# A change to a kernel

A Trainium2 kernel in raw Bass. Each change is traced through the code before it is run; then its result is given, and at the end why.

## The inputs

From the reference program:

~~~python
kernel_name = 'mk_perceiver_d4_seqx_r8_e424c1'
~~~

The reference program's inputs, by name, type and shape:

~~~text
x: float32 [2, 128, 256]
ctx_2048: float32 [2, 2048, 256]
mask_BxS2_ik0: int32 [2, 2048]
mask_Bx1xSxS_fk0: float32 [2, 1, 128, 128]
mask_BxS2_ff1: float32 [2, 2048]
L0_xattn_Wq: float32 [256, 256]
L0_xattn_Wg: float32 [256, 256]
L0_xattn_bg: float32 [256]
L0_xattn_Wkv: float32 [512, 256]
L0_xattn_Wo: float32 [256, 256]
L0_attn_Wq: float32 [256, 256]
L0_attn_bq: float32 [256]
L0_attn_Wk: float32 [256, 256]
L0_attn_bk: float32 [256]
L0_attn_Wv: float32 [256, 256]
L0_attn_bv: float32 [256]
L0_attn_Wo: float32 [256, 256]
L0_attn_bo: float32 [256]
L0_ffn_W1: float32 [1024, 256]
L0_ffn_W2: float32 [256, 1024]
L0_ffn_W3: float32 [1024, 256]
L1_xattn_Wq: float32 [256, 256]
L1_xattn_bq: float32 [256]
L1_xattn_Wk: float32 [256, 256]
L1_xattn_bk: float32 [256]
L1_xattn_Wv: float32 [256, 256]
L1_xattn_bv: float32 [256]
L1_xattn_Wo: float32 [256, 256]
L1_xattn_bo: float32 [256]
L1_xattn_ln_gamma: float32 [256]
L1_xattn_ln_beta: float32 [256]
L1_xattn_residual_scale: float32 []
L1_attn_w_qkv: float32 [256, 6144]
L1_attn_w_o: float32 [2048, 256]
L1_ffn_weight: float32 [256, 256]
L1_ffn_norm_weight: float32 [256]
L2_xattn_Wq: float32 [256, 256]
L2_xattn_Wk: float32 [256, 256]
L2_xattn_Wv: float32 [256, 256]
L2_xattn_Wo: float32 [256, 256]
L2_xattn_gate: float32 [1, 32, 1, 1]
L2_attn_wq_a: float32 [256, 64]
L2_attn_q_a_norm_w: float32 [64]
L2_attn_wq_b: float32 [64, 2048]
L2_attn_wkv_a: float32 [256, 128]
L2_attn_kv_a_norm_w: float32 [64]
L2_attn_wkv_b: float32 [64, 2048]
L2_attn_wo: float32 [1024, 256]
L2_ffn_W_up: float32 [1024, 256]
L2_ffn_b_up: float32 [1024]
L2_ffn_W_down: float32 [128, 1024]
L2_ffn_b_down: float32 [128]
L2_ffn_W_q: float32 [1024, 128]
L2_ffn_keys: float32 [8, 45, 2, 64]
L2_ffn_down_embed: float32 [2048, 128]
L2_ffn_up_embed: float32 [2048, 256]
L3_xattn_Wq: float32 [256, 256]
L3_xattn_bq: float32 [256]
L3_xattn_Wk: float32 [256, 256]
L3_xattn_bk: float32 [256]
L3_xattn_Wv: float32 [256, 256]
L3_xattn_bv: float32 [256]
L3_xattn_Wqf: float32 [64, 16]
L3_xattn_Wkf: float32 [64, 16]
L3_xattn_Wo: float32 [256, 256]
L3_xattn_bo: float32 [256]
L3_attn_Wq: float32 [256, 256]
L3_attn_Wk: float32 [256, 256]
L3_attn_Wv: float32 [256, 256]
L3_attn_Wo: float32 [256, 256]
L3_ffn_gate_w: float32 [256, 64]
L3_ffn_bias: float32 [64]
L3_ffn_w_gate: float32 [64, 256, 96]
L3_ffn_w_up: float32 [64, 256, 96]
L3_ffn_w_down: float32 [64, 96, 256]
L3_ffn_ws_gate: float32 [256, 96]
L3_ffn_ws_up: float32 [256, 96]
L3_ffn_ws_down: float32 [96, 256]
~~~

## The kernel

This version passes the check below. Parts that the changes do not touch are left out, as marked.

~~~python
from contextlib import ExitStack
import numpy as np
import concourse.bass as bass
from concourse import mybir
ALU = mybir.AluOpType
ACT = mybir.ActivationFunctionType
AX = mybir.AxisListType.X
F32 = mybir.dt.float32
BF16 = mybir.dt.bfloat16
I32 = mybir.dt.int32
U32 = mybir.dt.uint32
P = 128
B = 2
D = 256
KC = D // P
T = B * P
S2 = 2048
NT = S2 // P
# ... lines 19 to 93 left out
    def __init__(self, widths):
        self.at, n = {}, 0
        for name, w in widths:
            self.at[name] = (n, w)
            n += w
        self.n = n
# ... lines 100 to 103 left out
    def __init__(self, env, name):
        self.env, self.nc, self.name = env, env.nc, name
        self.stack, self.sems = ExitStack(), []
        self.n = env.layers_begun
        env.layers_begun += 1
    def sb(self, name, shape, dt=F32):
        return self.stack.enter_context(self.nc.sbuf_tensor(f"{self.name}_{name}", shape, dt))
    def bank(self, name):
        return self.stack.enter_context(self.nc.psum_tensor(f"{self.name}_bank_{name}", [P, 512], F32))
    def banks(self, name, n):
        return self.stack.enter_context(self.nc.psum_tensor(f"{self.name}_banks_{name}", [P, n * 512], F32))
    def sem(self, name):
        s = self.nc.alloc_semaphore(f"{self.name}_{name}")
        self.sems.append(s)
        return s
# ... lines 119 to 129 left out
    def close(self):
        self.stack.close()
        self.env.previous_sems = self.sems
class Chain:
    def __init__(self, eng, sem):
        self.eng, self.sem, self.n = eng, sem, 0
# ... lines 136 to 140 left out
    def __init__(self, L, name, n=B):
        self.L, self.n = L, n
        self.sum, self.out = L.sb(f"{name}_plus_eps", [P, n]), L.sb(f"{name}_inv_sqrt", [P, n])
        self.s_sum, self.s_out = L.sem(f"{name}_plus_eps_ready"), L.sem(f"{name}_inv_sqrt_ready")
# ... lines 145 to 152 left out
    def __init__(self, L, bank):
        self.L, self.bank = L, bank
        self.xn = L.sb("xn", [P, B, D])
        self.xT = L.sb("xT", [P, KC, T])
        self.stats = L.sb("ln_stats", [P, B, 6])
        self.mv = L.sb("ln_mv", [P, B, 2])
        self.rstd = InvSqrt(L, "ln_var")
        self.s_norm = L.sem("normed")
        self.s_turn = L.sem("xn_turned")
        self.s_xT = L.sem("xT_ready")
# ... lines 163 to 176 left out
    def tensor(self, pe, idle=0):
        idle_products(self.L, self.bank, idle)
        turn(self.L, pe, self.bank, self.xn, self.s_norm, B, self.s_turn)
# ... lines 180 to 195 left out
class Tail:
    def __init__(self, L, y, bank_t, bank_o, wo, bias=None, ys=B):
        self.L, self.y, self.bank_t, self.bank_o, self.wo, self.bias, self.ys = L, y, bank_t, bank_o, wo, bias, ys
        self.yT = L.sb("yT", [P, KC, T])
        self.s_y = L.sem("y_ready")
        self.s_turn = L.sem("y_turned")
        self.s_yT = L.sem("yT_ready")
        self.s_out = L.sem("out_ready")
    def tensor(self, pe):
        nc = self.L.nc
        turn(self.L, pe, self.bank_t, self.y, self.s_y, self.ys, self.s_turn)
        idle_products(self.L, self.bank_o, 3)
        pe.wait_ge(self.s_yT, 1)
        for b in range(B):
            for k in range(KC):
                i = nc.tensor.matmul(self.bank_o[:, b * D:(b + 1) * D], self.yT[:, k, b * P:(b + 1) * P],
                                     self.wo[:, k * D:(k + 1) * D], start=(k == 0), stop=(k == KC - 1))
        i.then_inc(self.s_out, 1)
    def scalar(self, act):
        act.wait_ge(self.s_turn, 1)
        self.L.nc.scalar.activation(self.yT[:, :, :].rearrange("p k t -> p (k t)"), self.bank_t[:, :],
# ... lines 217 to 227 stand in the diff
        for k in range(KC):
            i = L.nc.tensor.matmul(bank[:, m * cols:(m + 1) * cols], w[:, k, m * P:(m + 1) * P], xT[:, k, :],
                                   start=(k == 0), stop=(k == KC - 1))
    return i
def project(L, bank, w, xT):
# ... lines 233 to 238 left out
class LinearRead:
    VW = P + 1
    def __init__(self, L, banks, qf, y, ys_scale=None):
        self.L, self.banks, self.qf, self.y = L, banks, qf, y
        self.kvd = L.sb("kv_blocks", [P, B, KC, P + 8])
        self.ksum = L.sb("k_sum", [P, B, KC, 1])
        self.z = L.sb("z", [P, B, D // 16])
        self.s_kvd, self.s_att = L.sem("kv_blocks_ready"), L.sem("attended")
    def blocks(self, dve, chain, b):
        nc, const = self.L.nc, self.L.env.const
# ... lines 249 to 254 left out
            i = nc.vector.tensor_scalar(self.kvd[:, b, c, P:P + 8], const("head16"), self.ksum[:, b, c, :], None, ALU.mult)
        i.then_inc(self.s_kvd, 1)
    def tensor(self, pe):
        for b in range(B):
            pe.wait_ge(self.s_kvd, b + 1)
            for c in range(KC):
                i = self.L.nc.tensor.matmul(self.banks[b][:, c * (P + 8):(c + 1) * (P + 8)],
                                            self.qf[:, c, b * P:(b + 1) * P], self.kvd[:, b, c, :], start=True, stop=True)
            i.then_inc(self.s_att, 1)
# ... lines 264 to 274 left out
L0X = Fields([("Wk", KC * D), ("Wq", KC * D), ("Wg", KC * D), ("Wv", KC * D), ("Wo", KC * D), ("bg", D)])
def pack_L0X(i):
    wk, wv = np.split(i["L0_xattn_Wkv"].T, 2, 1)
# ... lines 278 to 280 left out
def layer_L0X(env):
    L = Layer(env, "L0X")
# ... lines 283 to 285 left out
    wk, wv = (w(n).rearrange("p (k n) -> p k n", k=KC) for n in ("Wk", "Wv"))
    VW = LinearRead.VW
    bank_x, bank_q, bank_g = L.bank("xT"), L.bank("q_and_summary1"), L.bank("g_and_summary0")
    bank_k = [L.bank(f"k{j}") for j in range(3)]
    bank_m = [L.bank(f"moments{b}") for b in range(B)]
    bank_s = [bank_g, bank_q]
    head = Head(L, bank_x)
# ... lines 293 to 296 left out
    NB = 3
# ... lines 298 to 303 left out
    read = LinearRead(L, bank_s, qf, y)
    s_chain = L.sem("dve_chain")
    s_q, s_g, s_qmin, s_qexp, s_gt, s_gp, s_qf = (L.sem(n) for n in (
        "q_done", "g_done", "qmin_ready", "qexp_ready", "gate_tanh", "gpre_ready", "q_features"))
    s_k, s_kmin, s_kexp, s_kf, s_ks = (L.sem(n) for n in ("k_done", "kmin_ready", "kexp_ready", "k_features", "k_summed"))
# ... lines 309 to 313 left out
    env.prefetch(L, "L0A")
    block = env.block
    @block.sync
    def _(sp):
        L.begin(sp)
        for j in range(B * 4):
            sp.dma_start(tokens[:, j, :, :].rearrange("p t d -> p (t d)"), env.dram["L0X_tokens"][j]).then_inc(s_tok[j], 16)
# ... lines 321 to 326 stand in the diff
        def keys(i):
            b, t = pairs[i]
            if i == 0:
                pe.wait_ge(env.s_first, 32)
            else:
                env.wait_context(pe, b, 2 * t // 4 * 4)
            if i >= 3:
                pe.wait_ge(s_kf, i - 2)
            for u in range(2):
                for k in range(KC):
                    m = nc.tensor.matmul(bank_k[i % 3][:, u * D:(u + 1) * D], env.ctx(k, b, 2 * t + u), wk[:, k, :],
                                         start=(k == 0), stop=(k == KC - 1))
            m.then_inc(s_k, 1)
# ... lines 340 to 366 left out
        env.wait_weights(pe, "L0X")
        pe.wait_ge(head.s_xT, 1)
        project_T(L, bank_q, wq, head.xT).then_inc(s_q, 1)
        project(L, bank_g, wg, head.xT).then_inc(s_g, 1)
        for i in range(N):
            if i + 2 < N:
                keys(i + 2)
            moments(i)
            if i == NP + 1:
                pe.wait_ge(s_gt, 1)
                summary(0)
# ... lines 378 to 383 stand in the diff
        L.begin(pool)
        pool.wait_ge(env.s_consts, 16)
# ... lines 386 to 388 left out
    def _(act):
# ... lines 390 to 405 left out
        for i in range(1, N):
            exp_k(i)
# ... lines 408 to 413 stand in the diff
        L.begin(dve)
        chain = Chain(dve, s_chain)
        def k_min(i):
            dve.wait_ge(s_k, i + 1)
            if i >= NB:
                dve.wait_ge(s_kexp, i - NB + 1)
            nc.vector.tensor_scalar(kmin[:, i % NB, :], bank_k[i % 3][:, :], 0.0, None, ALU.min).then_inc(s_kmin, 1)
# ... lines 421 to 468 left out
L0A = Fields([("Wq", KC * D), ("Wk", KC * D), ("Wv", KC * D), ("Wo", KC * D), ("bq", KC), ("bk", D), ("bv", D), ("bo", D)])
# ... lines 470 to 472 left out
def layer_L0A(env):
    L = Layer(env, "L0A")
    nc, w = env.nc, env.weights("L0A")
    wq, wk, wv = (w(n).rearrange("p (k n) -> p k n", k=KC) for n in ("Wq", "Wk", "Wv"))
# ... lines 477 to 482 stand in the diff
    qf, kf = L.sb("q_feature", [P, KC, T]), L.sb("k_feature", [P, B, D])
    vo = L.sb("v_ones", [P, B, KC, VW])
    read = LinearRead(L, bank_s, qf, y)
    s_chain, s_q, s_k, s_v, s_kv, s_sum = (L.sem(n) for n in
                                           ("dve_chain", "q_done", "k_done", "v_done", "k_and_v_ready", "summary_done"))
# ... lines 488 to 492 left out
        env.issue_prefetch(sp)
    @block.tensor
# ... lines 495 to 501 stand in the diff
        project_T(L, bank_q, wq, head.xT).then_inc(s_q, 1)
        pe.wait_ge(s_kv, 1)
        for b in range(B):
            for c in range(KC):
# ... lines 506 to 523 stand in the diff
        chain = Chain(dve, s_chain)
        nc.vector.memset(vo[:, :, :, P:VW], 1.0)
        head.vector(dve, chain)
        dve.wait_ge(s_k, 1)
        env.wait_weights(dve, "L0A")
        chain(nc.vector.tensor_tensor(kf[:, :, :], bank_k[:, :].rearrange("p (b n) -> p b n", b=B),
                                      w("bk").unsqueeze(1).to_broadcast([P, B, D]), ALU.add))
        nc.vector.tensor_scalar(kf[:, :, :], kf[:, :, :], 0.0, env.const("decay"), ALU.max, ALU.mult)
        dve.wait_ge(s_v, 1)
# ... lines 533 to 536 left out
        dve.wait_ge(s_q, 1)
# ... lines 538 to 541 left out
        qd = qf[:, :, :].rearrange("p c (b t) -> p (c b) t", b=B)
# ... lines 543 to 551 left out
HC = HID // P
L0F = Fields([("W1", KC * HID), ("W3", KC * HID), ("W2", HC * D)])
def pack_L0F(i):
    return [tiles(i["L0_ffn_W1"].T), tiles(i["L0_ffn_W3"].T), tiles(i["L0_ffn_W2"].T)]
def layer_L0F(env):
# ... lines 557 to 565 stand in the diff
    s_chain, s_w, s_wc, s_fly, s_g, s_u, s_e, s_h, s_o = (L.sem(n) for n in (
        "dve_chain", "w2_rows_done", "w2_copied", "butterfly_step", "gate_done", "up_done", "tanh_ready", "hidden_ready", "out_done"))
    JOBS = HC // 2
    env.prefetch(L, "L1X")
# ... lines 570 to 575 left out
    def _(pe):
        L.begin(pe)
        env.wait_weights(pe, "L0F")
        for j in range(JOBS):
            if j >= 2:
                pe.wait_ge(s_wc, j - 1)
            nc.tensor.matmul(bank_w[j % 2][:, :], env.const("hadamard"), w("W2")[:, j * 512:(j + 1) * 512],
                             start=True, stop=True).then_inc(s_w, 1)
        head.tensor(pe)
        pe.wait_ge(head.s_xT, 1)
        for j in range(JOBS):
            if j >= 2:
                pe.wait_ge(s_h, j - 1)
            for wt, bank, s in ((w1, bank_g, s_g), (w3, bank_u, s_u)):
                for m in range(2):
                    for k in range(KC):
                        at = (2 * j + m) * P
# ... lines 593 to 605 stand in the diff
        head.gpsimd(pool)
        L.clear_previous(pool)
        pool.wait_ge(s_wc, JOBS)
        src, dst = wa, wb
        for n, half in enumerate((1, 2, 4)):
# ... lines 611 to 620 left out
    def _(act):
        L.begin(act)
        for j in range(JOBS):
            act.wait_ge(s_w, j + 1)
            nc.scalar.activation(wa[:, 2 * j:2 * j + 2, :].rearrange("p a d -> p (a d)"), bank_w[j % 2][:, :], ACT.Copy,
                                 scale=0.5 * HID ** -0.5).then_inc(s_wc, 1)
            if j == 1:
                head.scalar(act)
        for j in range(JOBS):
            act.wait_ge(s_g, j + 1)
# ... lines 631 to 636 stand in the diff
        chain = Chain(dve, s_chain)
        head.vector(dve, chain)
        for j in range(JOBS):
# ... lines 640 to 645 left out
        dve.wait_ge(s_o, 1)
        x = env.x[:, :, :].rearrange("p b d -> p (b d)")
        nc.vector.tensor_tensor(x, x, bank_o[:, :], ALU.add).then_inc(env.s_layer, 1)
    L.close()
L1X = Fields([("Wq", KC * D), ("Wk", KC * D), ("Wv", KC * D), ("Wo", KC * D), ("bq", KC), ("bk", KC), ("bv", D),
              ("bo", D), ("gamma", D), ("beta", D), ("rs", 1)])
def pack_L1X(i):
    p = "L1_xattn_"
# ... lines 654 to 659 stand in the diff
    wq, wk, wv = (w(n).rearrange("p (k n) -> p k n", k=KC) for n in ("Wq", "Wk", "Wv"))
    NH, HD, CLIP = 16, 16, 50.0
    VW = HD + 1
    NPAIR = 3
# ... lines 664 to 678 stand in the diff
    oT = L.sb("readT", [P, 4 * P])
    rden = L.sb("inv_den", [P, B, NH])
# ... lines 681 to 701 stand in the diff
        L.begin(sp)
        sp.dma_start(mask_i[:, :], env.dram["L1X_mask"]).then_inc(s_mask, 16)
        env.issue_prefetch(sp)
# ... lines 705 to 729 stand in the diff
                pe.wait_ge(s_cl, 2 * n - 1)
            for c in range(KC):
                for r in range(4):
                    lo, at = 32 * r, (r % 2) * 512 + c * 2 * P
                    rhs = qd[lo:lo + 32, c, b, 2 * r:2 * r + 2, :].rearrange("p h t -> p (h t)")
                    i = nc.tensor.matmul(pair_s[(2 * n + r // 2) % NPAIR][:, at:at + 2 * P],
# ... lines 736 to 738 left out
        def read(u):
            b, t, half = u // per, u % per // 2, u % 2
            pe.wait_ge(s_p, u + 1)
            if half == 0 and t % 2 == 0:
                pe.wait_ge(s_vc, b * NV + t // 2 + 1)
            if b and u == b * per:
                pe.wait_ge(s_oc, b)
            for c in range(KC):
                for j in range(4):
# ... lines 748 to 752 left out
                    if c == KC - 1:
                        i.then_inc(s_o, 1)
        def turn_read(b):
            pe.wait_ge(s_oc, b + 1)
            if b:
                pe.wait_ge(tail.s_y, b)
# ... lines 759 to 799 stand in the diff
                read(2 * n - 2)
        for u in range(HALVES - 3, HALVES):
# ... lines 802 to 804 left out
    @block.gpsimd
    def _(pool):
# ... lines 807 to 832 stand in the diff
            act.wait_ge(s_cl, u + 1)
            if u >= NP:
                act.wait_ge(s_o, 4 * (u - NP + 1))
# ... lines 836 to 842 stand in the diff
        tail.scalar(act)
    @block.vector
# ... lines 845 to 863 stand in the diff
        nc.vector.tensor_scalar(drop[:, :], keep[:, :], -1.0, CLIP, ALU.add, ALU.mult).then_inc(s_keep, 1)
        dve.wait_ge(s_q, 1)
# ... lines 866 to 880 stand in the diff
            chain(nc.vector.tensor_scalar(rden[:, b, :], o[:, :, HD], 1e-8, None, ALU.add))
            chain(nc.vector.reciprocal(rden[:, b, :], rden[:, b, :]))
            nc.vector.tensor_tensor(y[:, b, :].rearrange("p (h e) -> p h e", h=NH), o[:, :, 0:HD],
                                    rden[:, b, :].unsqueeze(2).to_broadcast([P, NH, HD]), ALU.mult).then_inc(tail.s_y, 1)
        for n in range(TILES):
            for half in range(2):
                u = 2 * n + half
                dve.wait_ge(s_s[half], 2 * (n + 1))
                if u >= NP:
                    dve.wait_ge(s_p, u - NP + 1)
# ... lines 891 to 897 stand in the diff
        chain(nc.vector.tensor_scalar(rs[:, :], w("rs"), 0.0, 0.3, ALU.max, ALU.min))
        dve.wait_ge(tail.s_out, 1)
# ... lines 900 to 918 left out
NG = 16 // HG
# ... lines 920 to 926 left out
def layer_L1A(env):
    L = Layer(env, "L1A")
    nc, w = env.nc, env.weights("L1A")
    SCALE = P ** -0.5
    bank_x, bank_o = L.bank("xT"), L.bank("out")
    bank_qk = [L.bank(f"qk{j}") for j in range(2)]
    bank_v, bank_c = L.bank("v"), (L.bank("colsum"), bank_x)
    bank_s = [L.bank(f"scores{j}") for j in range(2)]
    head = Head(L, bank_x)
# ... lines 936 to 942 left out
    s_chain, s_qk, s_qkc, s_v, s_vc, s_s, s_nm, s_e, s_pn, s_c, s_val, s_out = (L.sem(n) for n in (
# ... lines 944 to 949 left out
        at = ((part * HG + h) * KC + k) * P
# ... lines 951 to 1056 left out
        chain = Chain(dve, s_chain)
        head.vector(dve, chain)
        def copy_values(g):
            for j in range(HG // 2):
                dve.wait_ge(s_v, g * (HG // 2) + j + 1)
                nc.vector.tensor_copy(vT[:, g % 2, 2 * j:2 * j + 2, :].rearrange("p h t -> p (h t)"),
                                      bank_v[:, :]).then_inc(s_vc, 1)
# ... lines 1064 to 1100 left out
    L = Layer(env, "L1F")
    nc, w = env.nc, env.weights("L1F")
    QP, QN, EPS_SCALE = 127.0, -128.0, 1e-5
    bank_x, bank_m, bank_w, bank_o = L.bank("xT"), L.bank("max"), L.bank("wsum"), L.bank("out")
    head = Head(L, bank_x)
# ... lines 1106 to 1114 left out
    s_chain, s_wabs, s_wsum, s_ms, s_am, s_mT, s_row, s_top, s_xq, s_turn, s_xqT, s_wq, s_out = (L.sem(n) for n in (
        "dve_chain", "w_abs_ready", "w_sum_done", "mean_square_ready", "abs_max_ready", "max_turned", "row_max_ready", "max_spread",
        "x_quantised", "xq_turned", "xqT_ready", "w_quantised", "out_done"))
# ... lines 1118 to 1156 left out
        chain = Chain(dve, s_chain)
# ... lines 1158 to 1208 left out
    def __init__(self, L, width, bank_s, bank_t, bank_o, mask):
        self.L, self.w, self.HT, self.NH = L, width, P // width, D // width
        self.bank_s, self.bank_t, self.bank_o, self.mask = bank_s, bank_t, bank_o, mask
        self.per = self.NH // self.G
        self.units = B * self.per
        self.qT, self.kT = L.sb("self_qT", [P, KC, T]), L.sb("self_kT", [P, KC, T])
        self.qd = L.sb("self_q_blocks", [P, B, KC, self.HT, P])
        self.vo = L.sb("self_v_ones", [P, B, self.NH, width + 1])
        self.e, self.pT = L.sb("self_exp", [P, 3, self.G, P]), L.sb("self_probsT", [P, 2, self.G * P])
        self.mx, self.inv = L.sb("self_minus_max", [P, 3, self.G]), L.sb("self_inv_den", [P, self.NH])
        self.s_qd, self.s_qd1, self.s_s, self.s_free, self.s_d, self.s_e, self.s_t, self.s_pT, self.s_o = (L.sem(n) for n in (
            "q_blocks_ready", "q_blocks_of_1_ready", "self_scores_done", "self_scores_taken", "self_max_ready", "self_exp_ready",
            "self_turned", "self_probsT_ready", "self_read_step"))
# ... lines 1222 to 1312 left out
    wk = i["L2_xattn_Wk"]
# ... lines 1314 to 1316 left out
def layer_L2X(env):
    L = Layer(env, "L2X")
    nc, w = env.nc, env.weights("L2X")
    wq, wk, wkp, wv = (w(n).rearrange("p (k n) -> p k n", k=KC) for n in ("Wq", "Wk", "Wkp", "Wv"))
    NH, HD, NC, NG = 32, 8, 3, 4
    TRIO = 3 * P
    VW, SCALE = HD + 1, HD ** -0.5
    LOWEST = float(np.finfo(np.float32).min)
    NR = 7
    ring = [L.bank(f"ring{j}") for j in range(NR)]
    bank_o = L.bank("read")
    head = Head(L, ring[2])
# ... lines 1329 to 1333 left out
    kT = L.sb("self_kT", [P, NC, B, P])
# ... lines 1335 to 1376 left out
    before = [NG * sum(sets[:s]) for s in range(NSTG + 1)]
# ... lines 1378 to 1394 left out
    at = {}
    class Turns:
        def __init__(self):
            self.uses = []
# ... lines 1399 to 1694 left out
        chain = Chain(dve, s_chain)
# ... lines 1696 to 1819 left out
    bv = np.asarray(i[p + "bv"]).reshape(2, 2, 4, 16)
    bv = np.concatenate([bv, np.zeros((2, 2, 4, 1), bv.dtype)], 3).transpose(1, 0, 2, 3).reshape(2, 1, 8 * VW3)
    wv = i[p + "Wv"].T.reshape(D, 2, 2, 4, 16).transpose(0, 1, 3, 2, 4).reshape(D, D)
# ... lines 1823 to 1826 left out
NK, RH, TOP, EMB = 45, 8, 8, P + D
# ... lines 1828 to 1831 left out
    keys = np.zeros((P, RH, 2 * NK), np.float32)
# ... lines 1833 to 1839 left out
def layer_L2F(env):
    L = Layer(env, "L2F")
# ... lines 1842 to 1844 left out
    (bank_p0, bank_p1), (bank_x, bank_h) = ([pr[:, j * 512:(j + 1) * 512] for j in range(2)] for pr in pair)
    bank_k = L.bank("keys")
    bank_s = [L.bank(f"sim{j}") for j in range(3)]
    bank_v, bank_kv = bank_s[2], bank_s[0:2]
    bank_e1 = bank_kv[1]
    head = Head(L, bank_x)
    xn, xT = head.xn, head.xT
    NR = 4
# ... lines 1853 to 1855 left out
    JOBS = HC // 4
# ... lines 1857 to 1859 left out
    qT = [beside_gather(r, at, RH * P).rearrange("p (j t) -> p j t", j=RH) for r, at in ((2, 0), (3, 1024))]
# ... lines 1861 to 1885 left out
    M = Layer(env, "L3X")
    env.layers_begun -= 1
    w3 = env.weights("L3X")
    NH, VW, NPAIR = 16, VW3, 8
    wq3, wk3, wv3 = (w3(n).rearrange("p (k n) -> p k n", k=KC) for n in ("Wq", "Wk", "Wv"))
    mask = M.sb("mask", [P, B * NT])
    kT = M.sb("kT", [P, 2, KC, 512])
    NB = 3
    kf, vo = M.sb("k_features", [P, NB, NPAIR, 2, FD]), M.sb("v_ones", [P, NB, NH * VW])
# ... lines 1895 to 1907 left out
     s_zero, s_kvc, s_kvt, s_kvm, s_att, s_y, s_yt, s_yT, s_out, s_x0) = (M.sem(n) for n in names)
# ... lines 1909 to 1951 left out
                i = nc.tensor.matmul(bank[:, n * 2 * NK:(n + 1) * 2 * NK], qT[b][:, j, :], w("keys")[:, j * 2 * NK:(j + 1) * 2 * NK],
                                     start=True, stop=True)
# ... lines 1954 to 1997 left out
        def keys(n, c):
            b, q = divmod(n, 4)
            env.wait_context(pe, b, 4 * q)
            if n == 0 and c == 0:
                pe.wait_ge(s_pre1, 1)
            else:
                pe.wait_ge(s_kc, 2 * n + c)
            for k in range(KC):
                i = nc.tensor.matmul(bank_k[:, :], wk3[:, k, c * P:(c + 1) * P], env.ctx4(k, b, q),
                                     start=(k == 0), stop=(k == KC - 1))
            i.then_inc(s_k, 1)
# ... lines 2009 to 2026 left out
        def values(n):
            b, t = steps[n]
            if n == 0:
                pe.wait_ge(s_simc, 3)
            else:
                pe.wait_ge(s_vc, n)
            for k in range(KC):
                i = nc.tensor.matmul(bank_v[:, 0:D], env.ctx(k, b, t), wv3[:, k, :], start=(k == 0), stop=(k == KC - 1))
            i.then_inc(s_v, 1)
# ... lines 2036 to 2178 left out
        for j, bank in enumerate((bank_k, bank_e1)):
# ... lines 2180 to 2194 left out
        def copy_keys(n, c):
            act.wait_ge(s_k, 2 * n + c + 1)
            if n >= 2:
                act.wait_ge(s_f, 8 * (n - 1))
            nc.scalar.activation(kT[:, n % 2, c, :], bank_k[:, :], ACT.Identity, bias=w3("bk")[:, c:c + 1]).then_inc(s_kc, 1)
# ... lines 2200 to 2271 left out
        chain = Chain(dve, s_chain)
# ... lines 2273 to 2275 left out
        for j, bank in enumerate((bank_p0, bank_p1)):
# ... lines 2277 to 2459 left out
    L = Layer(env, "L2A")
# ... lines 2461 to 2464 left out
    bank_r, bank_k, bank_t, bank_o = L.bank("q_swapped"), L.bank("k"), L.bank("v_and_turn"), L.bank("read")
    head = Head(L, bank_q[0])
# ... lines 2467 to 2472 left out
    qT, kT = L.sb("qT", [P, NH2, T]), L.sb("kT", [P, NH2, T])
# ... lines 2474 to 2484 left out
     s_o, s_oc, s_out) = (L.sem(n) for n in names)
    units = [(g, b) for g in range(NH2 // G) for b in range(B)]
    NU = len(units)
    NJ = NH2 // 2
    AHEAD = 4
    NV = 2 * B
# ... lines 2491 to 2608 left out
        def copy_k(j):
            act.wait_ge(s_k, j + 1)
            for u in range(2):
                nc.scalar.activation(kT[LAT * u:LAT * (u + 1), 2 * j + u, :], bank_k[LAT * u:LAT * (u + 1), 0:T],
                                     ACT.Copy).then_inc(s_kc, 1)
# ... lines 2614 to 2647 left out
        chain = Chain(dve, s_chain)
# ... lines 2649 to 2727 left out
    L = Layer(env, "L3A")
    nc, w = env.nc, env.weights("L3A")
    wq, wk, wv = (w(n).rearrange("p (k n) -> p k n", k=KC) for n in ("Wq", "Wk", "Wv"))
    bank_x, bank_v = L.bank("xT"), L.bank("v")
    bank_s, bank_t, bank_o = ([L.bank(f"{n}{j}") for j in range(2)] for n in ("scores", "turn", "read"))
    head = Head(L, bank_x)
    y = L.sb("y", [P, B, D])
    tail = Tail(L, y, bank_x, bank_v, w("Wo"))
    at = SmallAttention(L, 16, bank_s, bank_t, bank_o, lambda b: env.const("causal"))
    s_chain, s_q, s_k, s_v, s_qc, s_kc, s_vc = (L.sem(n) for n in ("dve_chain", "q_done", "k_done", "v_done", "q_copied", "k_copied",
                                                                   "v_copied"))
# ... lines 2739 to 2775 left out
        chain = Chain(dve, s_chain)
# ... lines 2777 to 2796 left out
NPAIR, SEAT = PER // 2, 64
# ... lines 2798 to 2813 left out
def layer_L3F(env):
    L = Layer(env, "L3F")
# ... lines 2816 to 2818 left out
    bank_x, bank_r, bank_y = L.bank("xT_and_hiddenT"), L.bank("router_and_weightsT"), L.bank("y")
    bank_ga, bank_gu, bank_o = L.bank("gathered"), L.bank("gate_up"), L.bank("expert_out")
    head = Head(L, bank_x)
    NR = 4
# ... lines 2823 to 2828 left out
    NB = 3
# ... lines 2830 to 3105 left out
    L.close()
PACKED = {"L0X": (L0X, pack_L0X), "L0A": (L0A, pack_L0A), "L0F": (L0F, pack_L0F), "L1X": (L1X, pack_L1X),
          "L1A": (L1A, pack_L1A), "L1F": (L1F, pack_L1F), "L2X": (L2X, pack_L2X), "L2A": (L2A, pack_L2A),
          "L2F": (L2F, pack_L2F), "L3X": (L3X, pack_L3X), "L3A": (L3A, pack_L3A), "L3F": (L3F, pack_L3F)}
EXTRA = {"L0X": EXTRA_L0X, "L1X": EXTRA_L1X, "L1A": EXTRA_L1A, "L2X": EXTRA_L2X, "L2F": EXTRA_L2F, "L3X": EXTRA_L3X, "L3F": EXTRA_L3F}
LAYERS = {"L0X": layer_L0X, "L0A": layer_L0A, "L0F": layer_L0F, "L1X": layer_L1X, "L1A": layer_L1A, "L1F": layer_L1F,
# ... lines 3112 to 3117 stand in the diff
        self.x = stack.enter_context(nc.sbuf_tensor("x", [P, B, D], F32))
        self.ctxT = stack.enter_context(nc.sbuf_tensor("ctxT", [P, B, 4, KC, S2 // 4], F32))
        self.consts = stack.enter_context(nc.sbuf_tensor("consts", [P, const_fields.n], F32))
        self.slots = [stack.enter_context(nc.sbuf_tensor(f"slot{j}", [P, SLOT], F32)) for j in range(2)]
        self.s_x, self.s_consts, self.s_first = (stack.enter_context(nc.semaphore(n)) for n in (
            "x_loaded", "consts_loaded", "first_keys_and_context_loaded"))
        self.s_ctx = [stack.enter_context(nc.semaphore(f"context_loaded{j}")) for j in range(B * 4)]
        self.s_w = {n: stack.enter_context(nc.semaphore(f"weights_{n}_loaded")) for n in self.order if n in PACKED}
        self.s_out = stack.enter_context(nc.semaphore("out_stored"))
# ... lines 3127 to 3132 stand in the diff
    def ctx(self, k, b, t):
        q, r = t // 4, t % 4
        return self.ctxT[:, b, q, k, r * P:(r + 1) * P]
    def ctx4(self, k, b, q):
        return self.ctxT[:, b, q, k, :]
    def wait_context(self, eng, b, t):
# ... lines 3139 to 3154 stand in the diff
    def load_context(self, sp, j):
# ... lines 3156 to 3162 stand in the diff
    with ExitStack() as stack:
        env = Env(nc, stack, dram, cf)
        with nc.Block("load") as block:
            @block.sync
            def _(sp):
                half, kw, n = S2 // 8, L0X.at["Wk"][1], L0X.n
                first, slot = dram["ctxT"][0].rearrange("p (k t) -> p k t", k=KC), env.slot("L0X")
                sp.dma_start(slot[:, 0:kw], dram["L0X"][:, 0:kw]).then_inc(env.s_first, 16)
                sp.dma_start(env.ctxT[:, 0, 0, :, 0:half], first[:, :, 0:half]).then_inc(env.s_first, 16)
                sp.dma_start(env.x[:, :, :], dram["x"].rearrange("b p d -> p b d")).then_inc(env.s_x, 16)
                sp.dma_start(env.consts[:, :], dram["consts"]).then_inc(env.s_consts, 16)
                sp.dma_start(env.ctxT[:, 0, 0, :, half:2 * half], first[:, :, half:2 * half]).then_inc(env.s_ctx[0], 16)
                sp.dma_start(slot[:, kw:n], dram["L0X"][:, kw:n]).then_inc(env.s_w["L0X"], 16)
        with nc.Block("layers") as block:
            env.block = block
# ... lines 3178 to 3183 stand in the diff
                sp.dma_start(out.rearrange("b p d -> p b d"), env.x[:, :, :]).then_inc(env.s_out, 16)
                sp.wait_ge(env.s_out, 16)
                for j in range(B * 4):
                    sp.wait_ge(env.s_ctx[j], 16)
def kernel(**inputs):
# ... lines 3189 to 3202 left out
    dram = {k[3:-5]: nc.dram_tensor(k, v.shape, _mybir.dt.from_np(v.dtype), kind="ExternalInput").ap()
# ... lines 3204 to 3208 left out
~~~

## The check

Each version is built for the chip and then run in the instruction-level simulator with its race detector on. The run must end, and the outputs must be finite and agree with the reference within bounds. A version can fail by a data race, a semaphore race, a deadlock, NaN or inf, wrong values, a read of memory that it has not written, or a refusal by the build. The simulator fills memory that was never written with NaN and refuses most reads of bytes that still belong to an earlier tile.

## Change 1, to the kernel above

~~~diff
--- before.py
+++ after.py
@@ -217,11 +217,11 @@
                                     ACT.Copy).then_inc(self.s_yT, 1)
     def vector(self, dve, chain):
         nc, x = self.L.nc, self.L.env.x[:, :, :].rearrange("p b d -> p (b d)")
-        dve.wait_ge(self.s_out, 1)
         if self.bias is not None:
             xb = self.L.env.x
             chain(nc.vector.tensor_tensor(xb[:, :, :], xb[:, :, :],
                                           self.bias.unsqueeze(1).to_broadcast([P, B, D]), ALU.add))
+        dve.wait_ge(self.s_out, 1)
         nc.vector.tensor_tensor(x, x, self.bank_o[:, :], ALU.add).then_inc(self.L.env.s_layer, 1)
 def project_T(L, bank, w, xT, n_out=KC, cols=T):
     for m in range(n_out):
@@ -321,6 +321,7 @@
             if j + 1 < B * 4:
                 env.load_context(sp, j + 1)
         env.issue_prefetch(sp)
+        env.load_weights(sp, "L1X")
     @block.tensor
     def _(pe):
         L.begin(pe)
@@ -378,6 +379,7 @@
         pe.wait_ge(s_qf, 1)
         summary(1)
         read.tensor(pe)
+        env.early.keys(pe, bank_k[1][:, :], 0, 0)
         tail.tensor(pe)
     @block.gpsimd
     def _(pool):
@@ -408,6 +410,7 @@
             if i == NP + 2:
                 copy_moments(0)
         copy_moments(1)
+        env.early.copy_keys(act, bank_k[1][:, :], 0, 0)
         tail.scalar(act)
     @block.vector
     def _(dve):
@@ -477,6 +480,7 @@
     VW = LinearRead.VW
     bank_x, bank_q, bank_k, bank_v = L.bank("xT"), L.bank("q"), L.bank("k"), L.bank("v")
     bank_s = [L.bank(f"summary{b}") for b in range(B)]
+    bank_e = [L.bank(f"early{j}") for j in range(2)]
     head = Head(L, bank_x)
     y = L.sb("y", [P, B, D])
     tail = Tail(L, y, bank_q, bank_k, w("Wo"), bias=w("bo"))
@@ -495,7 +499,8 @@
     def _(pe):
         L.begin(pe)
         env.wait_weights(pe, "L0A")
-        head.tensor(pe, 7)
+        env.early.keys(pe, bank_e[0][:, :], 0, 1)
+        head.tensor(pe, 3)
         pe.wait_ge(head.s_xT, 1)
         project(L, bank_k, wk, head.xT).then_inc(s_k, 1)
         project(L, bank_v, wv, head.xT).then_inc(s_v, 1)
@@ -506,18 +511,25 @@
                 m = nc.tensor.matmul(bank_s[b][:, c * VW:(c + 1) * VW], kf[:, b, c * P:(c + 1) * P], vo[:, b, c, :],
                                      start=True, stop=True)
             m.then_inc(s_sum, 1)
+        env.early.keys(pe, bank_e[1][:, :], 0, 2)
         read.tensor(pe)
         tail.tensor(pe)
+        pe.wait_ge(env.early.s_kc, 3)
+        env.early.keys(pe, bank_e[1][:, :], 0, 3)
     @block.gpsimd
     def _(pool):
         L.begin(pool)
         head.gpsimd(pool)
         L.clear_previous(pool)
+        env.early.set_ones(pool)
     @block.scalar
     def _(act):
         L.begin(act)
+        env.early.copy_keys(act, bank_e[0][:, :], 0, 1)
         head.scalar(act)
+        env.early.copy_keys(act, bank_e[1][:, :], 0, 2)
         tail.scalar(act)
+        env.early.copy_keys(act, bank_e[1][:, :], 0, 3)
     @block.vector
     def _(dve):
         L.begin(dve)
@@ -557,9 +569,10 @@
     L = Layer(env, "L0F")
     nc, w = env.nc, env.weights("L0F")
     w1, w3 = (w(n).rearrange("p (k n) -> p k n", k=KC) for n in ("W1", "W3"))
-    bank_x, bank_o = L.bank("xT"), L.bank("out")
+    bank_w = [L.bank(f"w2_{j}") for j in range(2)]
+    bank_x = L.bank("xT")
     bank_g, bank_u = ([L.bank(f"{n}{j}") for j in range(2)] for n in ("gate", "up"))
-    bank_w = [L.bank(f"w2_{j}") for j in range(2)]
+    bank_o = L.bank("out")
     head = Head(L, bank_x)
     e, r, h = L.sb("tanh", [P, 2, 512]), L.sb("sig", [P, 2, 512]), L.sb("hidden", [P, HC, T])
     wa, wb = L.sb("w2_a", [P, HC, D]), L.sb("w2_b", [P, HC, D])
@@ -593,13 +606,17 @@
                         i = nc.tensor.matmul(bank[j % 2][:, m * T:(m + 1) * T], wt[:, k, at:at + P], head.xT[:, k, :],
                                              start=(k == 0), stop=(k == KC - 1))
                 i.then_inc(s, 1)
+        pe.wait_ge(s_wc, JOBS)
+        env.early.keys(pe, bank_w[0][:, :], 0, 4)
         pe.wait_ge(s_fly, 3)
         pe.wait_ge(s_h, JOBS)
+        pe.wait_ge(env.early.s_kc, 4)
         for b in range(B):
             for m in range(HC):
                 i = nc.tensor.matmul(bank_o[:, b * D:(b + 1) * D], h[:, m, b * P:(b + 1) * P], wb[:, m, :],
                                      start=(m == 0), stop=(m == HC - 1))
         i.then_inc(s_o, 1)
+        env.early.values(pe, bank_w[1][:, :], 0, 0)
     @block.gpsimd
     def _(pool):
         L.begin(pool)
@@ -631,6 +648,7 @@
             if j >= 2:
                 act.wait_ge(s_h, j - 1)
             nc.scalar.activation(e[:, j % 2, :], bank_g[j % 2][:, :], ACT.Tanh, scale=0.5).then_inc(s_e, 1)
+        env.early.copy_keys(act, bank_w[0][:, :], 0, 4)
     @block.vector
     def _(dve):
         L.begin(dve)
@@ -654,6 +672,9 @@
     return [tiles(i[f"{p}W{n}"].T) for n in "qkvo"] + [per_channel(i[p + "bq"]), per_channel(i[p + "bk"])] + \
         [every_row(i[p + n]) for n in ("bv", "bo", "ln_gamma", "ln_beta", "residual_scale")]
 EXTRA_L1X = {"L1X_mask": lambda i: i["mask_BxS2_ik0"].reshape(B * NT, P).T}
+FRONT_K, FRONT_V = 7, 2
+K_STEPS = (4, 10, 13, 15, 19, 21, 23, 25, 27)
+V_STEPS = (1, 2, 3, 5, 7, 9, 11, 12, 14, 16, 17, 20, 24, 26)
 def layer_L1X(env):
     L = Layer(env, "L1X")
     nc, w = env.nc, env.weights("L1X")
@@ -664,15 +685,14 @@
     pair_s = [L.banks(f"scores{j}", 2) for j in range(NPAIR)]
     bank_p, bank_o = L.bank("proj"), L.bank("read")
     bank_q, bank_v, bank_x = (pair_s[j][:, 0:512] for j in range(NPAIR))
-    front_k, front_v = (bank_p, pair_s[2][:, 512:1024]), (bank_v, pair_s[1][:, 512:1024])
+    early, bank_e = env.early, pair_s[0][:, 512:1024]
+    front_k, front_v = (bank_p, pair_s[2][:, 512:1024]), (bank_e, bank_v)
     head = Head(L, bank_x)
     y = L.sb("y", [P, B, D])
     tail = Tail(L, y, bank_q, bank_v, w("Wo"))
     qT = L.sb("qT", [P, KC, T])
     qd = L.sb("q_blocks", [P, KC, B, 8, P])
-    kT = L.sb("kT", [P, B, KC, S2])
-    vop = L.sb("v_ones", [P, NT, NH * VW + 32 - VW])
-    vo = vop[:, :, 0:NH * VW].rearrange("p t (h e) -> p t h e", e=VW)
+    kT, vop = early.kT, early.vop
     mask_i, keep, drop = L.sb("mask_int", [P, B * NT], I32), L.sb("keep", [P, B * NT]), L.sb("drop", [P, B * NT])
     NP = 3
     sc, pr = L.sb("clipped", [P, NP, 8 * P]), L.sb("probs", [P, NP, 8 * P])
@@ -681,21 +701,26 @@
     delta, dsq = L.sb("delta", [P, B, D]), L.sb("delta_stats", [P, B, 6])
     dmv, rs = L.sb("delta_mv", [P, B, 2]), L.sb("res_scale", [P, 1])
     dinv = InvSqrt(L, "delta_var")
-    (s_chain, s_mask, s_q, s_qd, s_k, s_kc, s_v, s_vc, s_cl, s_p, s_o, s_keep, s_oc, s_ot) = (L.sem(n) for n in (
-        "dve_chain", "mask_loaded", "q_done", "q_blocks_ready", "k_done", "k_copied", "v_done", "v_copied",
-        "clipped_ready", "probs_ready", "read_step", "mask_ready", "readT_copied", "read_turned"))
+    (s_chain, s_mask, s_q, s_qT, s_cl, s_p, s_o, s_keep, s_oc, s_ot) = (L.sem(n) for n in (
+        "dve_chain", "mask_loaded", "q_done", "qT_ready", "clipped_ready", "probs_ready", "read_step", "mask_ready",
+        "readT_copied", "read_turned"))
+    s_k, s_kc, s_v, s_vc = early.s_k, early.s_kc, early.s_v, early.s_vc
+    s_qd = [L.sem(f"q_blocks_of_{b}_ready") for b in range(B)]
     s_s = [L.sem(f"scores_done_half{half}") for half in range(2)]
     NJ = 4 * KC
     NV = NT // 2
     TILES = B * NT
     HALVES = 2 * TILES
     per = 2 * NT
-    k_step = {n: j for j, n in enumerate((1, 3, 7, 10, 15, 19, 22, 26))}
-    v_step = {n: j for j, n in enumerate((5, 8, 12, 14, 17, 21, 24, 27))}
+    k_step = {n: j for j, n in enumerate(K_STEPS, FRONT_K)}
+    v_step = {n: j for j, n in enumerate(V_STEPS, FRONT_V)}
     TURN = 18
     def placed(steps, n):
         return sum(m < n for m in steps)
     env.prefetch(L, "L1A")
+    def q_blocks(eng, c, b):
+        eng.tensor_tensor(qd[:, c, b, :, :], qT[:, c, b * P:(b + 1) * P].unsqueeze(1).to_broadcast([P, 8, P]),
+                          env.const("head16").unsqueeze(2).to_broadcast([P, 8, P]), ALU.mult).then_inc(s_qd[b], 1)
     block = env.block
     @block.sync
     def _(sp):
@@ -705,25 +730,6 @@
     @block.tensor
     def _(pe):
         L.begin(pe)
-        def project_k(b, j):
-            q, c = j // KC, j % KC
-            env.wait_context(pe, b, 4 * q)
-            if b == 0 and j >= 2:
-                pe.wait_ge(s_kc, j - 1)
-            for k in range(KC):
-                i = nc.tensor.matmul((bank_p if b else front_k[j % 2])[:, :], wk[:, k, c * P:(c + 1) * P], env.ctx4(k, b, q),
-                                     start=(k == 0), stop=(k == KC - 1))
-            i.then_inc(s_k, 1)
-        def project_v(b, j):
-            bank = bank_p if b else front_v[j % 2]
-            env.wait_context(pe, b, 2 * j // 4 * 4)
-            if b == 0 and j >= 2:
-                pe.wait_ge(s_vc, j - 1)
-            for u in range(2):
-                for k in range(KC):
-                    i = nc.tensor.matmul(bank[:, u * D:(u + 1) * D], env.ctx(k, b, 2 * j + u), wv[:, k, :],
-                                         start=(k == 0), stop=(k == KC - 1))
-            i.then_inc(s_v, 1)
         def scores(n):
             b, t = divmod(n, NT)
             if n:
@@ -759,41 +765,33 @@
             for j in range(4):
                 i = nc.tensor.transpose(bank_p[:, j * P:(j + 1) * P], oT[:, j * P:(j + 1) * P], env.const("ident"))
             i.then_inc(s_ot, 1)
-        env.wait_weights(pe, "L1X")
-        project_k(0, 0)
-        project_v(0, 0)
-        project_k(0, 1)
+        early.values(pe, front_v[1], 0, 1)
         head.tensor(pe)
-        project_k(0, 2)
+        early.keys(pe, front_k[0][:, :], 0, 5)
         pe.wait_ge(head.s_xT, 1)
         project_T(L, bank_q, wq, head.xT).then_inc(s_q, 1)
-        project_v(0, 1)
-        for j in range(3, 7):
-            project_k(0, j)
-        for j in range(2, 5):
-            project_v(0, j)
-        project_k(0, 7)
-        for j in range(5, NV):
-            project_v(0, j)
-        pe.wait_ge(s_qd, 1)
-        pe.wait_ge(s_vc, NV)
+        early.keys(pe, front_k[1], 0, 6)
+        pe.wait_ge(s_vc, FRONT_V)
         for n in range(TILES):
-            if n == 0:
-                pe.wait_ge(s_kc, NJ)
-            if n >= NT and n % 4 == 0:
-                pe.wait_ge(s_kc, NJ + KC * ((n - NT) // 4 + 1))
+            b, t = divmod(n, NT)
+            if t == 0:
+                pe.wait_ge(s_qd[b], KC)
+            if n % 4 == 0:
+                pe.wait_ge(s_kc, b * NJ + KC * (t // 4 + 1))
+            if n == 1:
+                pe.wait_ge(s_kc, FRONT_K)
             scores(n)
             if n >= 2:
                 read(2 * n - 3)
             if n in k_step or n in v_step or n == TURN:
-                pe.wait_ge(s_kc, NJ + placed(k_step, n))
-                pe.wait_ge(s_vc, NV + placed(v_step, n))
+                pe.wait_ge(s_kc, FRONT_K + placed(k_step, n))
+                pe.wait_ge(s_vc, FRONT_V + placed(v_step, n))
                 if n > TURN:
                     pe.wait_ge(tail.s_y, 1)
             if n in k_step:
-                project_k(1, k_step[n])
+                early.keys(pe, bank_p[:, :], *divmod(k_step[n], NJ))
             if n in v_step:
-                project_v(1, v_step[n])
+                early.values(pe, bank_p[:, :], *divmod(v_step[n], NV))
             if n == TURN:
                 turn_read(0)
             if n:
@@ -807,26 +805,21 @@
         L.begin(pool)
         head.gpsimd(pool)
         L.clear_previous(pool)
+        pool.wait_ge(s_qT, 1)
+        for c in range(KC):
+            q_blocks(nc.gpsimd, c, 1)
         dinv.gpsimd(pool)
     @block.scalar
     def _(act):
         L.begin(act)
-        def copy_k(b, j):
-            q, c = j // KC, j % KC
-            act.wait_ge(s_k, b * NJ + j + 1)
-            nc.scalar.activation(kT[:, b, c, q * 512:(q + 1) * 512], (bank_p if b else front_k[j % 2])[:, :], ACT.Identity,
-                                 bias=w("bk")[:, c:c + 1]).then_inc(s_kc, 1)
         def copy_read(b):
             act.wait_ge(s_o, 4 * (b + 1) * per)
             if b:
                 act.wait_ge(s_ot, b)
             nc.scalar.activation(oT[:, :], bank_o[:, :], ACT.Copy).then_inc(s_oc, 1)
-        env.wait_weights(act, "L1X")
-        copy_k(0, 0)
-        copy_k(0, 1)
         head.scalar(act)
-        for j in range(2, NJ):
-            copy_k(0, j)
+        for j in (5, 6):
+            early.copy_keys(act, front_k[j - 5][:, :], 0, j)
         act.wait_ge(s_keep, 1)
         for u in range(HALVES):
             n, half = divmod(u, 2)
@@ -836,7 +829,7 @@
             nc.scalar.activation(pr[:, u % NP, :], sc[:, u % NP, :], ACT.Exp, bias=drop[:, n:n + 1],
                                  scale=keep[:, n:n + 1]).then_inc(s_p, 1)
             if half == 0 and n in k_step:
-                copy_k(1, k_step[n])
+                early.copy_keys(act, bank_p[:, :], *divmod(k_step[n], NJ))
             if u == per + 1:
                 copy_read(0)
         copy_read(1)
@@ -845,19 +838,9 @@
     def _(dve):
         L.begin(dve)
         chain = Chain(dve, s_chain)
+        early.copy_values(dve, front_v[0], 0, 0)
         head.vector(dve, chain)
-        nc.vector.memset(vo[:, :, :, HD], 1.0)
-        chain(nc.vector.memset(vop[:, :, NH * VW:], 1.0))
-        env.wait_weights(dve, "L1X")
-        bv = w("bv").rearrange("p (h e) -> p h e", h=NH).unsqueeze(1).to_broadcast([P, 2, NH, HD])
-        def add_v(b, j):
-            dve.wait_ge(s_v, b * NV + j + 1)
-            if b:
-                dve.wait_ge(s_o, 4 * (4 * j + 4))
-            nc.vector.tensor_tensor(vo[:, 2 * j:2 * j + 2, :, 0:HD],
-                                    (bank_p if b else front_v[j % 2])[:, :].rearrange("p (t h e) -> p t h e", t=2, h=NH), bv,
-                                    ALU.add).then_inc(s_vc, 1)
-        add_v(0, 0)
+        early.copy_values(dve, front_v[1], 0, 1)
         dve.wait_ge(s_mask, 16)
         chain(nc.vector.tensor_copy(drop[:, :], mask_i[:, :]))
         chain(nc.vector.tensor_scalar(keep[:, :], drop[:, :], 0.5, None, ALU.is_gt))
@@ -866,15 +849,15 @@
         for c in range(KC):
             i = nc.vector.tensor_scalar(qT[:, c, :], bank_q[:, c * T:(c + 1) * T], w("bq")[:, c:c + 1], HD ** -0.5,
                                         ALU.add, ALU.mult)
-        chain(i)
-        add_v(0, 1)
+        i.then_inc(s_qT, 1)
+        dve.wait_ge(s_qT, 1)
         for c in range(KC):
-            for b in range(B):
-                i = nc.vector.tensor_tensor(qd[:, c, b, :, :], qT[:, c, b * P:(b + 1) * P].unsqueeze(1).to_broadcast([P, 8, P]),
-                                            env.const("head16").unsqueeze(2).to_broadcast([P, 8, P]), ALU.mult)
-        i.then_inc(s_qd, 1)
-        for j in range(2, NV):
-            add_v(0, j)
+            q_blocks(nc.vector, c, 0)
+        def add_v(j):
+            b, j = divmod(j, NV)
+            if b:
+                dve.wait_ge(s_o, 4 * (4 * j + 4))
+            early.copy_values(dve, bank_p[:, :], b, j)
         def divide(b):
             dve.wait_ge(s_ot, b + 1)
             o = bank_p[:, :].rearrange("p (h e) -> p h e", e=32)
@@ -891,7 +874,7 @@
                 nc.vector.tensor_scalar(sc[:, u % NP, :], pair_s[u % NPAIR][:, :], CLIP, -CLIP, ALU.min,
                                         ALU.max).then_inc(s_cl, 1)
             if n in v_step:
-                add_v(1, v_step[n])
+                add_v(v_step[n])
             if n == TURN:
                 divide(0)
         divide(1)
@@ -3112,6 +3095,55 @@
           "L2X": layer_L2X, "L2A": layer_L2A, "L2F": layer_L2F, "L3A": layer_L3A, "L3F": layer_L3F}
 ORDER = ["L0X", "L0A", "L0F", "L1X", "L1A", "L1F", "L2X", "L2A", "L2F", "L3X", "L3A", "L3F"]
 SLOT = 30 * 256
+BEHIND = {"L1X": L0A}
+class EarlyKeys:
+    def __init__(self, env, stack):
+        self.env, self.nc = env, env.nc
+        self.kept = ExitStack()
+        self.kT = self.kept.enter_context(env.nc.sbuf_tensor("L1X_kT", [P, B, KC, S2], F32))
+        self.s_k, self.s_kc, self.s_v, self.s_vc, self.s_ones = (stack.enter_context(env.nc.semaphore(f"L1X_{n}")) for n in (
+            "keys_done", "keys_copied", "values_done", "values_copied", "values_ones_set"))
+    def open_values(self):
+        self.vop = self.kept.enter_context(self.env.nc.sbuf_tensor("L1X_v_ones", [P, NT, 16 * 17 + 32 - 17], F32))
+    def vo(self):
+        return self.vop[:, :, 0:16 * 17].rearrange("p t (h e) -> p t h e", e=17)
+    def close(self):
+        self.kept.close()
+    def weight(self, name):
+        return self.env.weights("L1X")(name).rearrange("p (k n) -> p k n", k=KC)
+    def set_ones(self, pool):
+        self.nc.gpsimd.memset(self.vo()[:, :, :, 16], 1.0).then_inc(self.s_ones, 1)
+        self.nc.gpsimd.memset(self.vop[:, :, 16 * 17:], 1.0).then_inc(self.s_ones, 1)
+    def keys(self, pe, bank, b, j):
+        q, c = j // KC, j % KC
+        wk = self.weight("Wk")
+        self.env.wait_weights(pe, "L1X")
+        self.env.wait_context(pe, b, 4 * q)
+        for k in range(KC):
+            i = self.nc.tensor.matmul(bank, wk[:, k, c * P:(c + 1) * P], self.env.ctx4(k, b, q), start=(k == 0), stop=(k == KC - 1))
+        i.then_inc(self.s_k, 1)
+    def copy_keys(self, act, bank, b, j):
+        q, c = j // KC, j % KC
+        self.env.wait_weights(act, "L1X")
+        act.wait_ge(self.s_k, b * 4 * KC + j + 1)
+        self.nc.scalar.activation(self.kT[:, b, c, q * 512:(q + 1) * 512], bank, ACT.Identity,
+                                  bias=self.env.weights("L1X")("bk")[:, c:c + 1]).then_inc(self.s_kc, 1)
+    def values(self, pe, bank, b, j, us=(0, 1)):
+        wv = self.weight("Wv")
+        self.env.wait_weights(pe, "L1X")
+        self.env.wait_context(pe, b, 2 * j // 4 * 4)
+        for u in us:
+            for k in range(KC):
+                i = self.nc.tensor.matmul(bank[:, u * D:(u + 1) * D], self.env.ctx(k, b, 2 * j + u), wv[:, k, :],
+                                          start=(k == 0), stop=(k == KC - 1))
+        if us[-1] == 1:
+            i.then_inc(self.s_v, 1)
+    def copy_values(self, dve, bank, b, j):
+        bv = self.env.weights("L1X")("bv").rearrange("p (h e) -> p h e", h=16).unsqueeze(1).to_broadcast([P, 2, 16, 16])
+        self.env.wait_weights(dve, "L1X")
+        dve.wait_ge(self.s_v, b * NT // 2 + j + 1)
+        self.nc.vector.tensor_tensor(self.vo()[:, 2 * j:2 * j + 2, :, 0:16],
+                                     bank.rearrange("p (t h e) -> p t h e", t=2, h=16), bv, ALU.add).then_inc(self.s_vc, 1)
 class Env:
     def __init__(self, nc, stack, dram, const_fields):
         self.nc, self.stack, self.dram, self.cf = nc, stack, dram, const_fields
@@ -3127,6 +3159,7 @@
         self.s_layer, self.s_cleared, self.s_begun = (stack.enter_context(nc.semaphore(n)) for n in (
             "layer_done", "layer_semaphores_cleared", "layer_begun"))
         self.next, self.layers_begun, self.previous_sems, self.block = None, 0, [], None
+        self.early = EarlyKeys(self, stack)
     order = ORDER
     def const(self, name):
         return self.cf.view(self.consts, name)
@@ -3139,16 +3172,17 @@
         if t % 4 == 0:
             eng.wait_ge(self.s_ctx[b * 4 + t // 4], 16)
     def slot(self, name):
-        return self.slots[self.order.index(name) % 2]
+        at = BEHIND[name].n if name in BEHIND else 0
+        return self.slots[self.order.index(name) % 2][:, at:at + PACKED[name][0].n]
     def weights(self, name):
         f = PACKED[name][0]
         return lambda field: f.view(self.slot(name), field)
     def wait_weights(self, eng, name):
         eng.wait_ge(self.s_w[name], 16)
     def load_weights(self, sp, name):
-        n = PACKED[name][0].n
-        assert n <= SLOT, (name, n)
-        sp.dma_start(self.slot(name)[:, 0:n], self.dram[name]).then_inc(self.s_w[name], 16)
+        n, at = PACKED[name][0].n, BEHIND[name].n if name in BEHIND else 0
+        assert at + n <= SLOT, (name, n)
+        sp.dma_start(self.slot(name), self.dram[name]).then_inc(self.s_w[name], 16)
     def prefetch(self, L, name):
         i = self.order.index(L.name) + 1
         self.next = self.order[i] if i < len(self.order) else None
@@ -3156,7 +3190,7 @@
         sp.dma_start(self.ctxT[:, j // 4, j % 4, :, :],
                      self.dram["ctxT"][j].rearrange("p (k t) -> p k t", k=KC)).then_inc(self.s_ctx[j], 16)
     def issue_prefetch(self, sp):
-        if self.next in PACKED:
+        if self.next in PACKED and self.next not in BEHIND:
             self.load_weights(sp, self.next)
 def build(nc, dram, out):
     cf = Fields([(n, a.shape[1]) for n, a in constants().items()])
@@ -3178,6 +3212,10 @@
             for name in env.order:
                 if name in LAYERS:
                     LAYERS[name](env)
+                if name == "L0X":
+                    env.early.open_values()
+                if name == "L1X":
+                    env.early.close()
             @block.sync
             def _(sp):
                 sp.wait_ge(env.s_layer, env.layers_begun)
~~~

### Trace

1. Hunks in order.
- `Tail.vector`: the `s_out` wait moves below the bias add on `x`.
- L0X sync: `load_weights(sp, "L1X")`, semaphore `s_w["L1X"]`, slot 1.
- L0X pe/act: early key 0 into `bank_k[1]`, copied to `early.kT`; `s_k`, `s_kc` now global.
- L0A: two new banks `bank_e`; keys 1, 2, 3; `set_ones` on `vop` from Pool, `s_ones`.
- L0F: banks reordered; key 4 into `bank_w[0]`; values 0 into `bank_w[1]`; new waits `s_wc`, `early.s_kc`.
- L1X: `FRONT_K`, `FRONT_V`, step tables, `front_k`, `front_v`, `bank_e`; `kT`, `vop` taken from `early`; `s_qT`, `s_qd[b]`; q blocks of b=1 on Pool; memsets, `project_k/v`, `copy_k`, old `add_v` removed.
- `EarlyKeys`, `BEHIND`, `slot`, `load_weights`, `issue_prefetch`; `open_values` after L0X, `close` after L1X.

2. Slot. L1X fields: 4×512 + 2 + 2 + 4×256 + 1 = 3077. L0A: 2048 + 2 + 768 = 2818. Sum 5895 ≤ 7680, so the assert holds. L1X has index 3, slot 1, columns 2818..5894; L0A uses 0..2817. Disjoint. The next load into slot 1 is L1F, issued in L1A as before. L1X weights load once, since `issue_prefetch` skips names in `BEHIND`.

3. SBUF space. `kT` is 2×2×2048×4 = 32 KiB per partition, now live in L0X, L0A, L0F. `vop` is 16×287×4 = 18368 bytes, live from L0A. Fixed: `ctxT` 32 KiB, slots 60 KiB, `x` 2 KiB. The `tokens`, `consts` and `HID` lines are left out, so the total cannot be formed. Allocation order: `kT` sits above the slots, L0X closes, `vop` opens, L1X closes, then `early.close()`. That is last in, first out.

4. `Tail.vector`. Can the bias add on `x` now run before readers of `x` finish? In L0A the DVE reaches it after the read stage, which follows `s_q`, which follows `s_xT` and the norm. All readers of `x` are upstream. The chain still orders the bias add before the final add.

5. L0X key 0 into `bank_k[1]`. It follows `read.tensor(pe)`, which waited on `s_kvd`, raised by DVE after the summary. Earlier readers of `bank_k` (`k_min` and the feature step behind `s_kf`) precede the last `moments`; those lines are left out, but `keys(i)` gates bank reuse on `s_kf`. The copy waits `s_k >= 1`. L0A has banks 0..7: x, q, k, v, summary0/1, early0/1; eight fits.

6. L0A. Key 1 goes into `bank_e[0]` (bank 6), copy waits `s_k >= 2`. Key 2 goes into `bank_e[1]`, copy waits 3. Key 3 reuses `bank_e[1]` behind `pe.wait_ge(env.early.s_kc, 3)`: copies 0, 1, 2 give 3. Deadlock test: act order is copy1, head, copy2, tail, copy3; pe order is key1, head, key2, tail, key3. They match.

7. Key 3 and its copy run after the tail, so `s_layer` does not cover them. L0F banks: w0=0, w1=1, x=2, gate=3,4, up=5,6, out=7. Bank 7 is `bank_o`, written after `pe.wait_ge(env.early.s_kc, 4)`, which is copy 3. Closed. Bank 6 was read by copy 1, before `head.scalar` in L0A, upstream of that layer's end.

8. L0F. Key 4 into `bank_w[0]` follows `s_wc >= JOBS`, the last read of both `bank_w`. Values 0 goes into bank 1 after the out matmuls. In L1X `pair_s[0]` is banks 0,1, so `bank_e` is bank 1 and `front_v[0]` is the same physical bank. `copy_values` waits `s_v >= 0+0+1`. The bytes were written under the tensor `L0F_bank_w2_1`, which `L.close()` freed; they are read under `L1X_banks_scores0`, with no write under that name before the read.

9. That is the first suspicion: `early.copy_values(dve, front_v[0], 0, 0)` is the first DVE instruction of L1X. Writers of `pair_s[0][:, 512:1024]` in L1X: only `scores(0)` with r=1, `at = 512 + c*256`, which comes after `pe.wait_ge(s_vc, FRONT_V)`, hence after this read. `project_T` writes `bank_q`, columns 0..511 only. So the read finds bytes that still belong to L0F's tensor. The simulator refuses most reads of bytes that still belong to an earlier tile. This holds on every schedule.

10. Is anything met earlier? Bank 0: copy 4 of `bank_w[0]` in L0F against `project_T` into `bank_q` in L1X. The pe waits `head.s_xT`, raised by act after copy 4 in its queue, and this comes after the read of step 9 anyway. `set_ones` writes column 16 of each head and the tail 272..286, disjoint from the 0:16 columns that `copy_values` writes. The two Pool memsets are disjoint from each other. `vop` lands on L0X's freed SBUF; Pool writes after `L.begin(pool)`, whose body is left out.

11. `s_ones`. It is incremented twice and no printed line waits on it. The reader is `read(u)` on pe in L1X. An indirect order exists only if later Pool work signals after the memsets complete; L0F's Pool raises `s_fly`, which pe waits on. Any race here would be met later than step 9, since `read(0)` needs `s_vc >= 1`.

12. L1X counts. Keys: 7 + 9 steps = 16. Values: 2 + 14 = 16. At n=4 the wait is `s_kc >= 4`; n=8 needs 6; n=12 needs 8, key 7 at step 4; n=16 needs 10, keys 8, 9 at steps 10, 13; n=28 needs 16, key 15 at step 27. `bank_p` reuse at n=1 waits `s_kc >= 7` and `s_vc >= 2`. The n=1 `s_kc >= FRONT_K` wait frees `pair_s[2]` upper half. Values j=2 at step 1 is needed by `read(8)` at n=5. Value 8 at step 11 waits `s_o >= 16`, long met. Value 15 at step 26 waits `s_o >= 128`, met by n=17. These close.

13. `q_blocks` on Pool reads SBUF only, legal, behind `s_qT`; each `s_qd[b]` reaches 2 = KC from one engine. `head.tensor` into `bank_x` and key 6 into bank 5 are different banks.

14. Weighing. The read of `front_v[0]` under a new tensor name, with data left by the closed L0F bank, is certain on every schedule and comes first in L1X. The unwaited `s_ones` would be met only later, and pe's wait on `s_fly` follows its memsets. A space refusal cannot be computed from the printed lines. The forecast is a refused read of another tile's data in `early.copy_values(dve, front_v[0], 0, 0)`.

Verdict before the run: it reads memory that it has not written, or goes out of bounds (chance of passing: 12 in 100).

### Result

The version read memory that it had not written, or went out of bounds.

~~~text
RuntimeError: Attempt to read data for psum tensor L1X_banks_scores0 (id: 25) accessed memory that's potentially conflicting with
  - L0F_bank_w2_1 (line 112, 
~~~

## Trying a fix

Step 9 found it: `L1X_banks_scores0` (id 25) is the tensor read through `front_v[0]`, and `L0F_bank_w2_1`, whose entry gives line 112 before the message is cut, holds the value product. The repair must read it under L0F's name; step 11's unwaited `s_ones` gets a wait there.

~~~diff
--- before.py
+++ after.py
@@ -665,4 +665,6 @@
         x = env.x[:, :, :].rearrange("p b d -> p (b d)")
         nc.vector.tensor_tensor(x, x, bank_o[:, :], ALU.add).then_inc(env.s_layer, 1)
+        dve.wait_ge(env.early.s_ones, 2)
+        env.early.copy_values(dve, bank_w[1][:, :], 0, 0)
     L.close()
 L1X = Fields([("Wq", KC * D), ("Wk", KC * D), ("Wv", KC * D), ("Wo", KC * D), ("bq", KC), ("bk", KC), ("bv", D),
@@ -839,5 +841,4 @@
         L.begin(dve)
         chain = Chain(dve, s_chain)
-        early.copy_values(dve, front_v[0], 0, 0)
         head.vector(dve, chain)
         early.copy_values(dve, front_v[1], 0, 1)
~~~

The product is now written and read as `bank_w[1]`, and the copy still gives the first of two `s_vc` counts. `scores(0)` waits for both before it writes bank 1, so the copy may follow `s_layer`. No space is added. Both `s_ones` increments come from L0A, so the wait cannot deadlock, and `s_vc` carries the memsets to TensorE. The remaining risk is a hidden fault in L1X's new order or in left-out `begin` lines. Chance of passing: 77 in 100.

The patched version passed the check.

The run confirms that the value copy is legal inside L0F; the patched version was not run on a chip. The patch ends the refusal by reading the product under L0F's name. The copy reads the same bytes behind the same `s_v` wait, so for this read the patch only quiets the check. L0F's name was not the only way: the product could also have been written in L1X, through `bank_e`. It gives up making this copy in L1X, and `bank_e` stays in `front_v` unused. The `s_ones` wait is not needed here, since `pe` waits on `s_fly` in L0F; it could also stand on `pe` before L1X's first `read`.

## Why change 1 failed

The rule comes from the check: most reads, through another tensor, of bytes that still belong to an earlier tensor are refused. Before the change, L1X wrote each `front_v` bank itself in `project_v`, before `add_v` read it. Only the checker objects to the late read: the `s_v` wait orders it after the matmuls, and the Trainium skill, PSUM — Partial Sum Buffer, states that PSUM data persists until overwritten (chip not run).

The trace in hindsight. Steps 8 and 9 decided it. Step 12 holds on a recount, first in "needed by `read(8)` at n=5". Values j=2 holds tiles 4 and 5, and u=8 is tile 4, half 0, so that is right; "met by n=17" is right as well: `s_o >= 128` needs `read(31)`, issued at n=17 as `read(2 * n - 3)`. One word of step 9 is too strong: `scores(0)` is the first writer of `pair_s[0][:, 512:1024]` in L1X, not the only one, since `scores(1)` with r=3 and later tiles write it too; all of them come after the read, so the step's conclusion stands. Steps 3, 5 and 10 rested on left-out lines. The patched version settles the space doubt of step 3. It waits on `s_ones`, so its run does not by itself settle the doubt of step 11; `pe`'s wait on `s_fly` in L0F does.

To carry over. When a result is left in PSUM or SBUF past the close of its tensor, check that no later read takes it through a new tensor placed on the same bytes; the simulator refuses most such reads, so the read should go through the tensor that was written.
